# A change to a kernel

A Trainium2 kernel in raw Bass. Each change is traced through the code before it is run; then its result is given, and at the end why.

## The inputs

From the reference program:

~~~python
kernel_name = 'mk_lm_tower_d1_tok_ids2048_r4_e46c6d'
~~~

The reference program's inputs, by name, type and shape:

~~~text
x: int32 [16, 256]
L0_tok_emb_table: float32 [128, 512]
L0_tok_norm_weight: float32 [512]
L0_tok_proj_weight: float32 [512, 512]
L0_attn_Wq: float32 [512, 512]
L0_attn_Wk: float32 [512, 512]
L0_attn_Wv: float32 [512, 512]
L0_attn_Wo: float32 [512, 512]
L0_attn_gamma: float32 [32]
L0_attn_beta: float32 [32]
L0_ffn_SU_ug: float32 [512]
L0_ffn_SU_dp: float32 [2048]
L0_ffn_Wscale_ug: float32 [4096]
L0_ffn_Wscale_dp: float32 [512]
L0_ffn_W_up: float32 [2048, 512]
L0_ffn_W_gate: float32 [2048, 512]
L0_ffn_W_down: float32 [512, 2048]
~~~

## The kernel

This version passes the check below. Parts that the changes do not touch are left out, as marked.

~~~python
from contextlib import ExitStack
import concourse.bass as bass
from concourse import mybir
ALU = mybir.AluOpType
ACT = mybir.ActivationFunctionType
AX = mybir.AxisListType
F32 = mybir.dt.float32
F16 = mybir.dt.float16
I32 = mybir.dt.int32
U32 = mybir.dt.uint32
P = 128
SLOTS = 32
# ... lines 13 to 15 left out
TINY = 1e-30
EXPONENT = 0x7F800000
RING = 3
# ... lines 19 to 22 left out
WO_SQUARES_AT = (4, 5, 6, 7)
# ... lines 24 to 37 stand in the diff
SLOTS0 = 18
def units_before(s):
    return [UNIT_AT.index(s)] if s in UNIT_AT else []
def units_beside(s):
    return [TURNED + 2 * s, TURNED + 2 * s + 1] if s < UNITS_BESIDE else []
def down_squares(s):
    first = sum(DOWN_SQUARES[:s])
# ... lines 45 to 52 stand in the diff
          w_up, w_gate, w_down, c_square, c_half, c_column, out):
    VOCAB, D = emb.shape
    BATCH, SEQ = x.shape
    DH = gamma.shape[0]
    H = D // DH
    INTER = w_up.shape[0]
    DC = D // P
    FT = INTER // P
    T = 512
    NB = BATCH * SEQ // T
    QUADS = H // 4
    GROUPS = 2 * INTER // 512
    UNITS = GROUPS * DC
# ... lines 66 to 68 left out
    x_rows = x.rearrange("(n s) t -> n (s t)", s=2)
    x_cols = x.rearrange("(n s) (c p) -> n p (s c)", s=2, p=P)
    out_rows = out.rearrange("(n s) (c p) d -> n (s c) p d", s=2, p=P)
# ... lines 72 to 76 left out
    with ctx:
        def sb(name, shape, dt=F32):
            return ctx.enter_context(nc.sbuf_tensor(name, shape, dt))
# ... lines 80 to 85 stand in the diff
        val = sb("val", [P, 2, H, DH + 1], F16)
        wo_t = sb("wo_t", [P, 2, DC, D], F16)
        c16 = sb("c16", [P, 640], F16)
        ident16, cum0, cum1 = c16[:, 0:128], c16[:, 128:384], c16[:, 384:512]
        iota_row = c16[:, 512:640]
# ... lines 91 to 93 left out
        eps_col, iota_col = ccol[:, 0:2], ccol[:, 2:3]
        hid = sb("hid", [P, 2, FT, T], F16)
        xT = sb("xT", [P, 2, DC, T], F16)
        h1 = sb("h1", [P, 2, 4, D])
        oT = sb("oT", [P, QUADS, 2, T], F16)
        prod = sb("prod", [P, 2, T])
# ... lines 100 to 109 stand in the diff
        sg = sb("sg", [P, T])
        x16 = sg[:, :].bitcast(F16).rearrange("p (l d) -> p l d", l=2)
        a32 = sb("a32", [P, T])
        h_row = sb("h_row", [P, D])
        o_out = [a32, a32, a32, h_row]
# ... lines 115 to 131 left out
        HID = [words(hid[:, i // 2, 8 * (i % 2):8 * (i % 2) + 8, :].rearrange("p a b -> p (a b)")) for i in range(4)]
        GU = [words(wgu[:, n, :, :, :, :].rearrange("p a b c d -> p (a b c d)")) for n in range(GROUPS)]
        WD = [words(wd[:, i, :, :, :, :].rearrange("p q a b c -> p (q a b c)")) for i in range(DC)]
        OT, XT = [words(t[:, :, :, :].rearrange("p a b c -> p (a b c)")) for t in (oT, xT)]
# ... lines 136 to 141 left out
        qk2, ones = XT[:, 0:1024], late[:, 1664:1792]
# ... lines 143 to 150 left out
        p16_odd = hid[:, 0, 0:8, :].rearrange("p (l j) t -> p l j t", l=2)
        ident, hada = late[:, 1536:1664], late[:, 1664:1792]
        ss, rn, rnp, inv = [late[:, 1792 + 32 * i:1824 + 32 * i] for i in range(4)]
        eb, eb2, ssd, st4, red, ssw = [late[:, 1920 + 16 * i:1936 + 16 * i] for i in range(6)]
        banks = [ctx.enter_context(nc.psum_tensor(f"bank{i}", [P, 512], F32)) for i in range(8)]
        GATE, UP = banks[0:2], banks[2:4]
        Y = banks[0:4]
        PICK = banks[4:6]
# ... lines 159 to 167 stand in the diff
        names = """c_land e_land nw_land p_land w_land0 w_land1 w_land2 w_land3 par_land h_stored
        gu_land0 gu_land1 gu_land2 gu_land3 gu_land4 gu_land5 gu_land6 gu_land7 d_land0 d_land1 d_land2 d_land3
# ... lines 170 to 173 left out
        feat_ready score_ready a_sq a_hi a_lo v_hi v_lo wo_hi wo_lo wo_scale wo_sum
        wv_sq wv_ss wv_diag wo_sq pow_asked pow_given qk_turned qk_copied
# ... lines 176 to 181 stand in the diff
        flip_ready xc_done xhada_ready xThi_done xT_done
        gate_ready up_ready silu_done a_done ah_done al_done y_ready y_done y_last_done""".split()
        S = {n: sem(n) for n in names}
# ... lines 185 to 188 left out
        def unit_raw(x):
            if x < UNITS:
# ... lines 191 to 209 stand in the diff
            if x < TURNED:
                return S["st_lo"], x + 1
            return turning(x), 16 * ((x - TURNED) // RING + 1)
# ... lines 213 to 219 stand in the diff
        block = ctx.enter_context(nc.Block())
        @block.sync
        def _(sp):
# ... lines 223 to 248 left out
            sp.wait_ge(S["qk_ready"], 1)
# ... lines 250 to 259 stand in the diff
                nc.sync.dma_start(ids_c[:, :], x_cols[n, :, :]).then_inc(S["idc_land"], 16)
            def unit_turn(x):
                if x < UNITS:
                    sp.wait_ge(S["st_low"], x - TURNED + 1)
                else:
                    sp.wait_ge(S["st_lo"], x - UNITS + TURNED + 1)
                nc.sync.dma_start_transpose(unit_home(x), stage_of(x).rearrange("p l d -> p (l d)"))\
                    .then_inc(turning(x), 16)
            def o_turn(n, q):
                if q == 0:
                    sp.wait_ge(S["wo_ready"], 4 * n)
                sp.wait_ge(S["ol_done"], QUADS * n + q + 1)
                nc.sync.dma_start_transpose(oT[:, q, :, :].rearrange("p l (m t) -> p (l m) t", t=P),
                                            o16.rearrange("p l d -> p (l d)")).then_inc(S["oT_land"], 16)
            def x_turn(n, m):
                sp.wait_ge(S["xl_done"], 4 * n + m + 1)
# ... lines 276 to 309 stand in the diff
        def _(pool):
# ... lines 311 to 350 left out
            def product(n, h):
                if h < H:
                    pool.wait_ge(S["ph_done"], H * n + h + 1)
                    pair_of_head = p_pair(n, h)
# ... lines 355 to 360 stand in the diff
                    q = sums_at.index(s)
                    pool.wait_ge(S["oh_done"], QUADS * n + q + 1)
# ... lines 363 to 376 left out
            def feed(b, s):
                if s < FT:
                    pool.wait_ge(S["ah_done"], FT * b + s + 1)
                    nc.gpsimd.tensor_tensor(hid[:, 1, s, :], a32[:, :], hid[:, 0, s, :], ALU.subtract)\
                        .then_inc(S["al_done"], 1)
            def row_power(m):
                pool.wait_ge(S["ve_done"], m + 1)
# ... lines 384 to 389 stand in the diff
                if s == 10:
# ... lines 391 to 398 left out
            def pair(b, s):
                if s:
                    product(b + 1, s)
                feed(b, s)
                if s == 0:
# ... lines 404 to 409 stand in the diff
                product(1, s)
                attend(1, s)
                if s == BOUND_BESIDE + 1:
# ... lines 413 to 420 stand in the diff
        @block.vector
        def _(dve):
# ... lines 423 to 449 left out
            def unit_low(x):
# ... lines 451 to 456 left out
                else:
                    nc.vector.scalar_tensor_tensor(stage_of(x)[:, 1, :], unit_raw(x), unit_scale(x), stage_of(x)[:, 0, :],
# ... lines 459 to 465 stand in the diff
                    dve.wait_ge(S["d_mix"], k)
                link(nc.vector.tensor_tensor(v[:, :, 1, :], v[:, :, 0, :], v[:, :, 1, :], ALU.subtract))
                nc.vector.scalar_tensor_tensor(v[:, :, 0, :], v[:, :, 0, :], 2.0, v[:, :, 1, :], ALU.mult, ALU.subtract)\
# ... lines 469 to 481 stand in the diff
                e, e2 = eb[:, c], eb2[:, c]
# ... lines 483 to 504 left out
            def fit_scale():
# ... lines 506 to 512 left out
                link(nc.vector.tensor_tensor(gl[:, 12:13], gl[:, 12:13], gl[:, 8:9], ALU.mult))
# ... lines 514 to 530 stand in the diff
            dve.wait_ge(S["hada16_ready"], 1)
            link(nc.vector.memset(ones, 1.0))
# ... lines 533 to 618 left out
# ... lines 619 to 631 stand in the diff
                for k in range(2):
                    z = HEADS[k][:, :, DH:DH + 1].rearrange("p (m h) a -> p m (h a)", m=2)
                    last = nc.vector.tensor_tensor(zr[:, 2 * k:2 * k + 2, :], z,
# ... lines 635 to 651 left out
            def xT_low(n, m):
                dve.wait_ge(S["xThi_done"], 4 * n + m + 1)
                c = slice(m * P, (m + 1) * P)
                nc.vector.tensor_tensor(xT[:, 1, :, c], PICK[1][:, :].rearrange("p (k t) -> p k t", t=P), xT[:, 0, :, c],
                                        ALU.subtract).then_inc(S["xT_done"], 1)
            def row_of(n, m):
                return h1[:, n % 2, m, :] if isinstance(n, int) else h1[:, bass.ds(n % 2, 1), m, :].rearrange("p a d -> p (a d)")
            def row_sum(n, m):
                i = 4 * n + m
# ... lines 661 to 666 stand in the diff
# ... lines 667 to 697 left out
            def tail():
                for m in range(4):
# ... lines 700 to 713 left out
                    if m == 3:
# ... lines 715 to 720 stand in the diff
                if s < FT:
                    i = FT * b + s
                    dve.wait_ge(S["silu_done"], i + 1)
                    dve.wait_ge(S["up_ready"], i + 1)
                    if s:
                        dve.wait_ge(S["al_done"], i)
                    nc.vector.scalar_tensor_tensor(a32[:, :], bank[:, :], kap[:, s:s + 1], sg[:, :],
                                                   ALU.mult, ALU.mult).then_inc(S["a_done"], 1)
            def finish(b, m):
                i = 4 * b + m
                dve.wait_ge(S["y_ready"], i + 1)
                if m:
                    dve.wait_ge(S["stored"], 16 * i)
                nc.vector.scalar_tensor_tensor(o_out[m][:, :], Y[m][:, :], k_d,
                                               h1[:, bass.ds(b % 2, 1), m, :].rearrange("p a d -> p (a d)"),
                                               ALU.mult, ALU.add).then_inc(S["y_done" if m < 3 else "y_last_done"], 1)
            att_low(0)
            att_low(1)
            for s in range(SLOTS0):
# ... lines 740 to 757 left out
                if s == 9:
# ... lines 759 to 782 stand in the diff
                    bound_low(1)
# ... lines 784 to 787 left out
                if s == FIT_BESIDE + 1:
                    bound_low(2)
                if s == FIT_BESIDE + 2:
# ... lines 791 to 797 stand in the diff
# ... lines 798 to 813 left out
        def _(act):
            squares = {}
            def square_sum(dst, src, name, unused=sg[:, :], **kw):
                if squares:
                    act.wait_ge(S[squares["last"]], squares[squares["last"]])
                squares[name] = squares.get(name, 0) + 1
                squares["last"] = name
                out = unused if len(src.shape) == 2 else unused.rearrange("p (k d) -> p k d", d=src.shape[2])
                nc.scalar.activation(out, src, ACT.Square, accum_out=dst, **kw).then_inc(S[name], 1)
            def copy(dst, src, **kw):
                return nc.scalar.activation(dst, src, ACT.Copy, **kw)
            def gu_square(n, i):
# ... lines 826 to 829 left out
                square_sum(ss[:, column(n) + i:column(n) + i + 1], raw[n][:, i, :], "gu_ss",
                           unused=sg[:, :] if n < 4 else HID[1][:, 0:512])
            def down_square(j, i):
# ... lines 833 to 839 stand in the diff
                    act.wait_ge(S["turned"], x + 1)
                    copy(wgu[:, n, i, 0, :, :].rearrange("p k f -> p (k f)"), TURN[x % 3][:, :]).then_inc(S["st_hi"], 1)
# ... lines 842 to 846 left out
                if x < UNITS:
                    act.wait_ge(S["gu_scaled"], x // 8 + 1)
                    copy(unit_raw(x), unit_raw(x), scale=unit_scale(x)).then_inc(S["st_scaled"], 1)
# ... lines 850 to 856 stand in the diff
# ... lines 857 to 910 left out
            def product(n, s):
                if s == 0 and not first(n):
                    act.wait_ge(S["count_ready"], n + 1)
                    act.wait_ge(S["p_done"], H * n)
                    copy(cnt[:, :], COUNT[:, :]).then_inc(S["count_copied"], 1)
# ... lines 916 to 923 stand in the diff
            def head_high(n, q):
                act.wait_ge(S["o_done"], QUADS * n + q + 1)
                if not first(n) and not (isinstance(n, int) and q == 0):
                    act.wait_ge(S["oT_land"], 16 * (QUADS * (n - 1) + q))
# ... lines 928 to 972 left out
            def down_unit(v):
# ... lines 974 to 981 stand in the diff
                    i = FT * b + s
                    act.wait_ge(S["gate_ready"], i + 1)
# ... lines 984 to 989 stand in the diff
# ... lines 990 to 1005 left out
# ... lines 1006 to 1025 stand in the diff
            act.wait_ge(S["stored"], 64)
            with act.Fori(1, NB - 1) as b:
                for s in range(SLOTS):
# ... lines 1029 to 1041 left out
        def _(pe):
# ... lines 1043 to 1050 left out
            def split_mm(dst, w, v, first, final):
                mm(dst, w[0], v[0], start=first, stop=False)
                mm(dst, w[0], v[1], start=False, stop=False)
                return mm(dst, w[1], v[0], start=False, stop=final)
# ... lines 1055 to 1061 left out
            def unit_turn(x):
                n, i = unit_place(x)
                ring_wait(x)
                pe.wait_ge(S["st_diag"], x + 1)
                turn(TURN[x % 3], lambda k: raw[n][:, i, k * P:(k + 1) * P], lambda k: unit_diag[x % 4], S["turned"])
            def wo_turn(k):
                ring_wait(TURNED + k)
# ... lines 1069 to 1082 stand in the diff
            def small_unit(u):
# ... lines 1084 to 1114 left out
            for i in range(2):
                pe.wait_ge(S["t_copied"], 8 + 4 * i)
                for k in range(DC):
                    last = mm(QKV[i][:, :], xTf[:, k * P:(k + 1) * P], small_t[1 + i][:, k, :],
                              start=(k == 0), stop=(k == DC - 1))
                last.then_inc(S["qk_ready"], 1)
# ... lines 1121 to 1128 stand in the diff
            count(0, COUNT0)
# ... lines 1130 to 1149 left out
            def wo_sum():
                pe.wait_ge(S["prm_copied"], 1)
                pe.wait_ge(S["wo_scale"], 1)
                mm(SUMS[:, 0:2], ones, st4[:, 4:6], start=True, stop=True).then_inc(S["wo_sum"], 1)
            def attend(n, s):
                if s == 0 and not first(n):
# ... lines 1156 to 1171 stand in the diff
                if s in heads_at:
                    q = heads_at.index(s)
                    pe.wait_ge(S["pl_done"], H * n + 4 * q + 4)
# ... lines 1175 to 1214 left out
            def x_mix(n, m):
# ... lines 1216 to 1219 left out
# ... lines 1220 to 1225 stand in the diff
                if m == 0 and first(n):
                    pe.wait_ge(S["oT_done"], QUADS)
# ... lines 1228 to 1248 left out
            def feed_half(s, half, bank, done):
                n, i = 2 * (s // 4) + half, s % 4
                for k in range(DC):
# ... lines 1252 to 1257 stand in the diff
                    pe.wait_ge(S["al_done"], FT * b + 4 * part + 4)
                    if part == 0:
                        pe.wait_ge(S["silu_done"], FT * b + FT - 1)
# ... lines 1261 to 1282 stand in the diff
            for s in range(SLOTS0):
# ... lines 1284 to 1290 left out
                if s in WO_UNIT_AT:
# ... lines 1292 to 1334 stand in the diff
        "L0_attn_Wo", "L0_attn_gamma", "L0_attn_beta", "L0_ffn_SU_ug", "L0_ffn_SU_dp", "L0_ffn_Wscale_ug",
# ... lines 1336 to 1345 left out
    half = np.concatenate([ident, causal[:P], causal[P:, P:], np.tile(np.arange(P), (P, 1))], axis=1)
# ... lines 1347 to 1365 left out
~~~

## The check

Each version is built for the chip and then run in the instruction-level simulator with its race detector on. The run must end, and the outputs must be finite and agree with the reference within bounds. A version can fail by a data race, a semaphore race, a deadlock, NaN or inf, wrong values, a read of memory that it has not written, or a refusal by the build. The simulator fills memory that was never written with NaN and refuses most reads of bytes that still belong to an earlier tile. The race detector takes semaphore waits and drains, with what follows from them, as order. Queue order serves between TensorE's matmuls and transposes, except in the row-tile case below; on another engine it does not order a compute instruction's write after an earlier compute instruction's read, whatever the distance. It also counts as data races, when nothing orders them, two engines on one PSUM bank and 32-partition quadrant, reads included; two matmuls from different row tiles of one tiling mode into one bank and quadrant; and two Pool instructions in which different Q7 cores both read or both write the same 16 partitions, the cores being counted from each operand's start partition. A wait on an engine's compute instruction covers its earlier compute instructions. Most reads of SBUF or PSUM bytes last written under another tensor's name are refused, padding included.

## Change 1, to the kernel above

~~~diff
--- before.py
+++ after.py
@@ -24,14 +24,22 @@
 WO_UNIT_AT = (13, 14, 15, 16)
 DOWN_SQUARES = (3, 3, 3, 3, 2, 2)
 BOUND_BESIDE, FIT_BESIDE = 1, 6
-MIX_BESIDE = (2, 2, 3, 3, 4, 4, 5, 5, 6, 6, 7, 7, 8, 8, 9, 9)
-SPLIT_BESIDE = (10, 10, 10, 11, 11, 11, 12, 12, 12, 13, 13, 13, 14, 14, 14, 15)
+MIXED_BEFORE = 4
+MIX_BESIDE = (1, 2, 3, 4, 5, 6, 7, 8, 9, 10, 11, 12)
+SPLIT_BESIDE = (9, 10, 11, 13, 13, 13, 14, 14, 14, 15, 15, 15, 16, 16, 17, 18)
+HADA_BESIDE = (10, 11, 12, 14, 14, 15, 15, 16, 16, 17, 18, 18, 19, 20, 21, 22)
 DOWN_ORDER = (3, 2, 0, 1)
 SUMS_AT = (4, 8, 12, 15)
 ROWS_AT = (17, 19, 21, 23)
 WO_AT = (18, 20, 22, 24)
 X_LOW_AT = (20, 22, 24, 26)
 X_MIX_AT = (23, 25, 27, 29)
+FETCH_AT = {0: ((1, 0), (1, 1)), 1: ((1, 2), (1, 3)), 3: ((2, 0), (2, 1)), 4: ((2, 2), (2, 3)),
+            7: ((3, 0), (3, 1)), 8: ((3, 2), (3, 3))}
+NEXT_AT = (12, 14, 18, 25)
+NEXT_AT0 = (11, 13, 15, 17)
+P_TURN_AT = {0: ((1, 0), (1, 1)), 1: ((1, 2), (1, 3)), 5: ((2, 0), (2, 1), (2, 2), (2, 3)),
+             9: ((3, 0), (3, 1), (3, 2), (3, 3))}
 HEADS_AT0 = (4, 8, 12, 16)
 O_AT0 = (5, 9, 13, 16)
 O_FLIP_AT0 = (6, 10, 14, 17)
@@ -45,8 +53,12 @@
     return range(first, first + DOWN_SQUARES[s]) if s < len(DOWN_SQUARES) else ()
 def down_splits(s):
     return [v for v in range(16) if SPLIT_BESIDE[v] == s]
-def down_third(s, i):
-    return down_splits(s - 1)[i:i + 1]
+def down_hadas(s):
+    return [v for v in range(16) if HADA_BESIDE[v] == s]
+def fetched(n, q, m):
+    if q == 0:
+        return 0, 4 * (n - 1) + m
+    return 1 + m, 3 * (n - 1) + q - 1
 def first(n):
     return isinstance(n, int) and n == 0
 def tower(nc, x, emb, norm_w, proj_w, wq, wk, wv, wo, gamma, beta, su_ug, su_dp, wsc_ug, wsc_dp,
@@ -80,6 +92,7 @@
         def sem(name):
             return ctx.enter_context(nc.semaphore(name))
         h_table = nc.dram_tensor("h_table", [VOCAB, D], F32, kind="Internal").ap()
+        att_tables = [nc.dram_tensor(f"att_table{q}", [VOCAB, 8 * P], F16, kind="Internal").ap() for q in range(QUADS)]
         wgu = sb("wgu", [P, GROUPS, 4, 2, DC, P], F16)
         wd = sb("wd", [P, DC, FT // 4, 2, 4, P], F16)
         att = sb("att", [P, 2, H, P], F16)
@@ -100,10 +113,16 @@
         x_mid = prod[:, 0, :]
         xn16 = prod[:, 1, :].bitcast(F16)
         p16 = sb("p16", [P, 2, 4, T], F16)
-        onehot = p16[:, 1, 3, :].rearrange("p (c v) -> p c v", c=4)
+        onehot0 = p16[:, 1, 3, :].rearrange("p (c v) -> p c v", c=4)
         cnt = sb("cnt", [P, T])
         onehotT = sb("onehotT", [P, T], F16)
+        onehot = onehotT[:, :].rearrange("p (c v) -> p c v", c=4)
+        p_even = att[:, :, :, :].rearrange("p l h v -> p (l h v)").rearrange("p (l j t) -> p l j t", l=2, j=4)
+        PB = [p_even, p16]
         ids_b = sb("ids_b", [P, T], I32)
+        stages = [ids_b[:, :].bitcast(F16)]
+        stages += [hid[:, l, f:f + 2, :].rearrange("p a b -> p (a b)") for f in (FT - 2, FT - 4) for l in range(2)]
+        ids_p = sb("ids_p", [P, 4], I32)
         ids_c = sb("ids_c", [P, 4], I32)
         ids_f = sb("ids_f", [P, 4])
         wide = sb("wide", [P, D])
@@ -159,9 +178,10 @@
         COUNT = banks[7]
         HEADS = [banks[6 + i][:, 0:8 * (DH + 1)].rearrange("p (i d) -> p i d", d=DH + 1) for i in range(2)]
         WOUT = banks[6:8]
-        GATE0, UP0, D_HADA = [banks[0], banks[1]] * 4 + [banks[0]] * 8, banks[2], [banks[3], banks[1]]
+        D_HADA = banks[4:6]
         COUNT0 = banks[2]
         SUMS = banks[3]
+        BOUND = [banks[3], banks[4], banks[4]]
         TURN_SMALL = [banks[4], banks[5], banks[0], banks[1]] * 3 + [banks[0], banks[3]] * 2
         TURN = banks[0:3]
         VT, PROJ, QKV, QK_TURN, SCORE = banks[6], banks[7], [banks[7], banks[6], banks[1]], banks[4:6], banks[4:8]
@@ -176,6 +196,7 @@
         gu_ss gu_rn gu_pow gu_scaled turned st_diag st_scaled st_hi st_lo st_low turn_land0 turn_land1 turn_land2
         d_ss d_mix sc_ready bound_asked bound_sum bound_low bound_pow bound_done
         d_hada d_hi d_lo oT_land xn_land
+        tab_stored idp_land pg_land0 pg_land1 pg_land2 pg_land3 pg_land4 pt_land0 pt_land1 pt_land2 pt_land3 pt_land4 ps_done
         onehotT_ready onehot_ready count_ready count_copied picked p_done ph_done pl_done
         heads_ready den_done rden_done o_done oh_done ol_done o_flipped oT_done
         wo_ready h1_done bn_done mv_done ve_done rstd_done xs_done xa_done xm_done xh_done xl_done
@@ -191,19 +212,19 @@
                 n, i = unit_place(x)
                 return raw[n][:, i, :]
             v = x - UNITS
-            return WD[DOWN_ORDER[v // 4]][:, 512 * (v % 4):512 * (v % 4) + 512]
+            return WD[DOWN_ORDER[v % 4]][:, 512 * (v // 4):512 * (v // 4) + 512]
         def unit_scale(x):
             if x < UNITS:
                 n, i = unit_place(x)
                 return rn[:, column(n) + i:column(n) + i + 1]
-            dt = DOWN_ORDER[(x - UNITS) // 4]
+            dt = DOWN_ORDER[(x - UNITS) % 4]
             return wsd_s[:, dt:dt + 1]
         def unit_home(x):
             if x < UNITS:
                 n, i = unit_place(x)
                 return wgu[:, n, i, :, :, :].rearrange("p l k f -> p (l k) f")
             v = x - UNITS
-            return wd[:, DOWN_ORDER[v // 4], v % 4, :, :, :].rearrange("p l f d -> p (l f) d")
+            return wd[:, DOWN_ORDER[v % 4], v // 4, :, :, :].rearrange("p l f d -> p (l f) d")
         def turning(x):
             return S[f"turn_land{(x - TURNED) % RING}"]
         def landed(x):
@@ -213,7 +234,9 @@
         def stage_of(x):
             return stage[(x - TURNED) % RING]
         def p_pair(n, h):
-            return p16_odd if first(n) and h // 4 % 2 else p16
+            if first(n):
+                return p16_odd if h // 4 % 2 else p16
+            return PB[h // 4 % 2]
         def pair_columns(v, g):
             return v[:, :].rearrange("p (w c) -> p w c", w=2)[:, :, 4 * g:4 * g + 4]
         ctx.enter_context(nc.allow_non_contiguous_dma(reason="short columns"))
@@ -250,10 +273,26 @@
             down_load(0)
             sp.wait_ge(S["qk_ready"], 2)
             down_load(1)
-            def load_ids_rows(n):
+            def store_tables():
+                sp.wait_ge(S["a_lo"], 4)
+                for q in range(QUADS):
+                    nc.sync.dma_start(att_tables[q].rearrange("t (l h v) -> t l h v", l=2, v=P),
+                                      att[:, :, 4 * q:4 * q + 4, :]).then_inc(S["tab_stored"], 16)
+            def load_gather_ids(n):
                 sp.wait_ge(S["c_land"], 16)
-                sp.wait_ge(S["onehotT_ready"], n)
-                nc.sync.dma_start(ids_b[:, :], x_rows[n:n + 1, :].broadcast_to([P, T])).then_inc(S["ids_land"], 16)
+                nc.sync.dma_start(ids_p[:, :], x_cols[n, :, :]).then_inc(S["idp_land"], 16)
+            def p_turn(n, q, m):
+                way, g = fetched(n, q, m)
+                sp.wait_ge(S[f"pg_land{way}"], 16 * g + 16)
+                if n == 1 and q == 0 and m == 0:
+                    sp.wait_ge(S["tab_stored"], 64)
+                    sp.wait_ge(S["picked"], H)
+                if n == 1 and q == 1 and m == 0:
+                    sp.wait_ge(S["heads_ready"], QUADS)
+                elif m == 0 and (n, q) != (1, 0):
+                    sp.wait_ge(S["heads_ready"], QUADS * n + q - 1)
+                nc.sync.dma_start_transpose(PB[q % 2][:, :, :, m * P:(m + 1) * P].rearrange("p l j t -> p (l j) t"),
+                                            stages[way]).then_inc(S[f"pt_land{way}"], 16)
             def load_ids_columns(n):
                 sp.wait_ge(S["c_land"], 16)
                 sp.wait_ge(S["hrow_land"], 64 * n)
@@ -276,34 +315,67 @@
                 sp.wait_ge(S["xhada_ready"], 4 * n + m)
                 nc.sync.dma_start_transpose(xn16.rearrange("p (k t) -> p k t", t=P),
                                             x16.rearrange("p l d -> p (l d)")).then_inc(S["xn_land"], 16)
-            def block_io(b):
-                if b + 1 < NB:
-                    if b:
-                        for q in range(QUADS):
-                            o_turn(b + 1, q)
-                    x_turn(b + 1, 0)
+            def store(b, m):
+                sp.wait_ge(S["c_land"], 16)
+                if m < 3:
+                    sp.wait_ge(S["y_done"], 3 * b + m + 1)
+                else:
+                    sp.wait_ge(S["y_last_done"], b + 1)
+                nc.sync.dma_start(out_rows[b, m, :, :], o_out[m][:, :]).then_inc(S["stored"], 16)
+            def last_unit_turns(s):
+                for v in down_splits(s):
+                    unit_turn(UNITS + v)
+            def first_block():
+                for s in range(SUMS_AT[3] + 1):
+                    for x in units_beside(s) + [UNITS + v for v in down_splits(s)]:
+                        unit_turn(x)
+                    for q, m in P_TURN_AT.get(s, ()):
+                        p_turn(1, q, m)
+                    if s == 10:
+                        load_gather_ids(2)
+                    if s in (13, 15):
+                        p_turn(2, 0, (s - 13) // 2)
+                    if s in SUMS_AT:
+                        o_turn(1, SUMS_AT.index(s))
+                for s in (16, 17, 18):
+                    last_unit_turns(s)
+                p_turn(2, 0, 2)
                 for m in range(4):
-                    if b + 2 < NB and m == 2:
-                        load_ids_rows(b + 2)
-                    if b + 2 < NB and m == 3:
-                        load_ids_columns(b + 2)
-                    sp.wait_ge(S["c_land"], 16)
+                    x_turn(1, m)
+                p_turn(2, 0, 3)
+                load_ids_columns(2)
+                for m in range(4):
+                    store(0, m)
+            def block_io(b, n):
+                for q in range(QUADS):
+                    for m in range(4):
+                        if q < 3:
+                            p_turn(n, q + 1, m)
+                        elif n < NB - 1 and m < 2:
+                            p_turn(n + 1, 0, m)
+                    if q == 2 and n < NB - 1:
+                        load_gather_ids(n + 1)
+                    o_turn(n, q)
+                if n < NB - 1:
+                    p_turn(n + 1, 0, 2)
+                x_turn(n, 0)
+                for m in range(4):
+                    if m == 3 and n < NB - 1:
+                        p_turn(n + 1, 0, 3)
+                        load_ids_columns(n + 1)
+                    store(b, m)
                     if m < 3:
-                        sp.wait_ge(S["y_done"], 3 * b + m + 1)
-                    else:
-                        sp.wait_ge(S["y_last_done"], b + 1)
-                    nc.sync.dma_start(out_rows[b, m, :, :], o_out[m][:, :]).then_inc(S["stored"], 16)
-                    if b + 1 < NB and m < 3:
-                        x_turn(b + 1, m + 1)
-            load_ids_rows(1)
+                        x_turn(n, m + 1)
+            load_gather_ids(1)
+            store_tables()
             load_ids_columns(1)
-            for s in range(SUMS_AT[3] + 1):
-                for x in units_beside(s) + [UNITS + v for v in down_splits(s)]:
-                    unit_turn(x)
-                if s in SUMS_AT:
-                    o_turn(1, SUMS_AT.index(s))
-            for b in range(NB):
-                block_io(b)
+            for m in range(4):
+                p_turn(1, 0, m)
+            first_block()
+            for b in range(1, NB - 1):
+                block_io(b, b + 1)
+            for m in range(4):
+                store(NB - 1, m)
             sp.wait_ge(S["stored"], 16 * 4 * NB)
             sp.wait_ge(S["h_stored"], 16)
         @block.gpsimd
@@ -355,6 +427,29 @@
                     nc.gpsimd.tensor_tensor(pair_of_head[:, 1, h % 4, :], prod[:, h % 2, :], pair_of_head[:, 0, h % 4, :],
                                             ALU.subtract)\
                         .then_inc(S["pl_done"], 1)
+            def gather(n, q, m):
+                way, g = fetched(n, q, m)
+                pool.wait_ge(S["h_stored"], 16)
+                pool.wait_ge(S["idp_land"], 16 * n)
+                if first(n - 1) and q == 0 and m == 0:
+                    pool.wait_ge(S["tab_stored"], 64)
+                    pool.wait_ge(S["onehotT_ready"], 1)
+                if q == 1 and m == 0:
+                    if first(n - 1):
+                        pool.wait_ge(S["t_ready"], 20)
+                        pool.wait_ge(S["feat_ready"], 2)
+                    else:
+                        pool.wait_ge(S["y_ready"], 4 * n - 4)
+                if not (first(n - 1) and (q == 1 or q == 0 and m == 0)):
+                    pool.wait_ge(S[f"pt_land{way}"], 16 * g)
+                nc.gpsimd.indirect_dma_start(stages[way], None, att_tables[q],
+                                             bass.IndirectOffsetOnAxis(ids_p[:, m:m + 1].bitcast(U32), axis=0))\
+                    .then_inc(S[f"pg_land{way}"], 16)
+            def fetch(n, s):
+                for q, m in FETCH_AT.get(s, ()):
+                    gather(n, q, m)
+                if s in NEXT_AT and n < NB - 1:
+                    gather(n + 1, 0, NEXT_AT.index(s))
             def attend(n, s):
                 sums_at, wo_at = (O_AT0, ()) if first(n) else (SUMS_AT, WO_AT)
                 if s in sums_at:
@@ -384,6 +479,8 @@
                 power(rstd[:, m:m + 1], ve[:, m:m + 1]).then_inc(S["rstd_done"], 1)
             for s in range(SLOTS0):
                 product(0, s)
+                if s in NEXT_AT0:
+                    gather(1, 0, NEXT_AT0.index(s))
                 attend(0, s)
                 if s == 6:
                     pair_power(1)
@@ -404,6 +501,7 @@
                     product(b + 1, s)
                 attend(b + 1, s)
             for s in range(SLOTS):
+                fetch(1, s)
                 feed(0, s)
                 for x in units_beside(s):
                     unit_low(x)
@@ -413,8 +511,9 @@
                     bound_power(1)
                 if s == FIT_BESIDE + 1:
                     bound_power(2)
-            with pool.Fori(1, NB - 1) as b:
+            for b in range(1, NB - 1):
                 for s in range(SLOTS):
+                    fetch(b + 1, s)
                     pair(b, s)
             for s in range(SLOTS):
                 feed(NB - 1, s)
@@ -459,7 +558,9 @@
                                                    ALU.mult, ALU.subtract).then_inc(S["st_lo"], 1)
             def down_mix(k):
                 dt = DOWN_ORDER[k // 4]
-                if k % 4 == 0:
+                if k == 0:
+                    dve.wait_ge(S["d_land3"], 16)
+                if k % 4 == 0 and k >= MIXED_BEFORE:
                     dve.wait_ge(S["d_ss"], k + 4)
                 v = halves(WD[dt], P << k % 4)
                 if k % 4:
@@ -469,13 +570,13 @@
                     .then_inc(S["d_mix"], 1)
             def down_unit(v):
                 dve.wait_ge(S["d_hi"], v + 1)
-                w = wd[:, DOWN_ORDER[v // 4], v % 4, :, :, :].rearrange("p l f d -> p l (f d)")
-                half = v % 4 // 2
+                w = wd[:, DOWN_ORDER[v % 4], v // 4, :, :, :].rearrange("p l f d -> p l (f d)")
+                half = v // 8
                 nc.vector.scalar_tensor_tensor(w[:, 1, :], D_HADA[v % 2][:, :], s_w[:, half:half + 1], w[:, 0, :],
                                                ALU.mult, ALU.subtract).then_inc(S["d_lo"], 1)
             def bound_low(i):
                 dve.wait_ge(S["bound_sum"], i + 1)
-                nc.vector.tensor_scalar(red[:, 4 + i:5 + i], SUMS[:, i:i + 1], TINY, None, ALU.max)\
+                nc.vector.tensor_scalar(red[:, 4 + i:5 + i], BOUND[i][:, i:i + 1], TINY, None, ALU.max)\
                     .then_inc(S["bound_low"], 1)
             def half_terms(i):
                 c, cu = slice(8 * i, 8 * i + 8), slice(FT + 8 * i, FT + 8 * i + 8)
@@ -514,17 +615,19 @@
                 link(nc.vector.reciprocal(gl[:, 15:16], gl[:, 12:13]))
                 nc.vector.tensor_scalar(k_d, gl[:, 15:16], 2.0 ** -24 / INTER ** 0.5, None, ALU.mult).then_inc(S["bound_done"], 1)
             def ids(n):
-                dve.wait_ge(S["ids_land"], 16 * (n + 1))
-                dve.wait_ge(S["picked"], H * n)
-                nc.vector.tensor_scalar(onehotT[:, :], ids_b[:, :], iota_col, None, ALU.is_equal)\
-                    .then_inc(S["onehotT_ready"], 1)
+                if first(n):
+                    dve.wait_ge(S["ids_land"], 16)
+                    nc.vector.tensor_scalar(onehotT[:, :], ids_b[:, :], iota_col, None, ALU.is_equal)\
+                        .then_inc(S["onehotT_ready"], 1)
+                else:
+                    dve.wait_ge(S["picked"], H)
+                    dve.wait_ge(S["count_ready"], n)
                 dve.wait_ge(S["idc_land"], 16 * (n + 1))
                 dve.wait_ge(S["onehot_ready"], 2 * n)
                 nc.vector.tensor_copy(ids_f[:, :], ids_c[:, :]).then_inc(S["onehot_ready"], 1)
                 dve.wait_ge(S["onehot_ready"], 2 * n + 1)
-                dve.wait_ge(S["heads_ready"], QUADS * n)
                 for c in range(4):
-                    last = nc.vector.tensor_scalar(onehot[:, c, :], iota_row, ids_f[:, c:c + 1], None, ALU.is_equal)
+                    last = nc.vector.tensor_scalar((onehot0 if first(n) else onehot)[:, c, :], iota_row, ids_f[:, c:c + 1], None, ALU.is_equal)
                 last.then_inc(S["onehot_ready"], 1)
             dve.wait_ge(S["c_land"], 16)
             nc.vector.tensor_copy(hada16[:, :], hada).then_inc(S["hada16_ready"], 1)
@@ -619,13 +722,30 @@
             def product(n, s):
                 if s < H:
                     i = H * n + s
-                    dve.wait_ge(S["picked"], i + 1)
-                    if s == 0:
-                        dve.wait_ge(S["count_copied"], n + 1)
-                    if not (isinstance(n, int) and i < 2):
+                    if first(n):
+                        dve.wait_ge(S["picked"], i + 1)
+                        if s == 0:
+                            dve.wait_ge(S["count_copied"], 1)
+                        if s >= 2:
+                            dve.wait_ge(S["pl_done"], i - 1)
+                        nc.vector.tensor_tensor(prod[:, s % 2, :], PICK[s % 2][:, :], cnt[:, :], ALU.mult)\
+                            .then_inc(S["p_done"], 1)
+                    else:
+                        halves_of = p_pair(n, s)
+                        if s % 4 == 0:
+                            for m in range(4) if s else (3,):
+                                way, g = fetched(n, s // 4, m)
+                                dve.wait_ge(S[f"pt_land{way}"], 16 * g + 16)
+                        if s == 1:
+                            dve.wait_ge(S["xhada_ready"], 4 * n)
                         dve.wait_ge(S["pl_done"], i - 1)
-                    nc.vector.tensor_tensor(prod[:, s % 2, :], PICK[s % 2][:, :], cnt[:, :], ALU.mult)\
-                        .then_inc(S["p_done"], 1)
+                        nc.vector.tensor_tensor(prod[:, s % 2, :], halves_of[:, 0, s % 4, :], halves_of[:, 1, s % 4, :], ALU.add)\
+                            .then_inc(S["ps_done"], 1)
+                        if s == 0:
+                            dve.wait_ge(S["count_copied"], n + 1)
+                        dve.wait_ge(S["ps_done"], i - H + 1)
+                        nc.vector.tensor_tensor(prod[:, s % 2, :], prod[:, s % 2, :], cnt[:, :], ALU.mult)\
+                            .then_inc(S["p_done"], 1)
             def head_rows(n, q):
                 i = QUADS * n + q
                 dve.wait_ge(S["heads_ready"], i + 1)
@@ -661,6 +781,10 @@
                 dve.wait_ge(S["wo_ready"], i + 1)
                 dve.wait_ge(S["hrow_land"], 64 if first(n) else 16 * (i + 1))
                 row = row_of(n, m)
+                if isinstance(n, int) and n == 1 and m < RING:
+                    dve.wait_ge(*landed(UNITS + 13 + m))
+                if isinstance(n, int) and n == 1 and m == RING:
+                    dve.wait_ge(S["bound_done"], 1)
                 nc.vector.scalar_tensor_tensor(row, WOUT[m % 2][:, :], k_o, row if first(n) else h_row[:, :], ALU.mult, ALU.add)\
                     .then_inc(S["h1_done"], 1)
                 dve.wait_ge(S["par_land"], PARAMS)
@@ -715,6 +839,7 @@
                         pair_norm(3)
                 xT_low(0, 2)
                 x_low(0, 3)
+                down_mix(MIXED_BEFORE - 1)
                 xT_low(0, 3)
                 pair_scale(3)
             def feed(b, s, bank):
@@ -759,24 +884,24 @@
                     wo_total()
                 if s == 11:
                     wo_fit()
+            for k in range(MIXED_BEFORE - 1):
+                down_mix(k)
             tail()
             for s in range(SLOTS):
                 if s == 0:
                     ids(1)
                 else:
                     product(1, s)
-                feed(0, s, UP0)
+                feed(0, s, UP[s % 2])
+                for v in down_hadas(s - 1):
+                    down_unit(v)
                 for v in down_splits(s):
                     unit_low(UNITS + v)
-                for v in down_third(s, 0) + down_third(s, 1):
-                    down_unit(v)
                 if s == 0:
                     product(1, s)
-                if s in (20, 24, 28):
-                    finish(0, (s - 20) // 4)
+                if s > FT + 12:
+                    finish(0, s - FT - 13)
                 attend(1, s)
-                for v in down_third(s, 2):
-                    down_unit(v)
                 if s == BOUND_BESIDE:
                     half_terms(1)
                 if s == BOUND_BESIDE + 1:
@@ -791,7 +916,7 @@
                     fit_scale()
                 for k, at in enumerate(MIX_BESIDE):
                     if at == s:
-                        down_mix(k)
+                        down_mix(MIXED_BEFORE + k)
             finish(0, 3)
             with dve.Fori(1, NB - 1) as b:
                 for s in range(SLOTS):
@@ -833,7 +958,10 @@
                 dt = DOWN_ORDER[j]
                 if i == 0:
                     act.wait_ge(S[f"d_land{dt}"], 16)
-                square_sum(ssd[:, 4 * dt + i:4 * dt + i + 1], WD[dt][:, 512 * i:512 * i + 512], "d_ss", unused=HID[1][:, 0:512])
+                    if j == 0:
+                        act.wait_ge(S["d_mix"], MIXED_BEFORE)
+                square_sum(ssd[:, 4 * dt + i:4 * dt + i + 1], WD[dt][:, 512 * i:512 * i + 512], "d_ss", unused=HID[1][:, 0:512],
+                           **({"scale": 2.0 ** (-0.5 * MIXED_BEFORE)} if j == 0 else {}))
             def unit_high(x):
                 if x < TURNED:
                     n, i = unit_place(x)
@@ -850,7 +978,7 @@
                     act.wait_ge(S["st_scaled"], x - TURNED + 1)
                     copy(stage_of(x)[:, 0, :], unit_raw(x)).then_inc(S["st_hi"], 1)
                 else:
-                    act.wait_ge(S["d_mix"], 4 * ((x - UNITS) // 4) + 4)
+                    act.wait_ge(S["d_mix"], 4 * min(x - UNITS, 3) + 4)
                     act.wait_ge(S["bound_done"], 1)
                     copy(stage_of(x)[:, 0, :], unit_raw(x), scale=unit_scale(x)).then_inc(S["st_hi"], 1)
             for dst, src in ((c16[:, :], c_half), (ccol[:, :], c_column), (gb[:, 0:DH], rows(gamma, DH)),
@@ -916,8 +1044,6 @@
                 if s < H:
                     i = H * n + s
                     act.wait_ge(S["p_done"], i + 1)
-                    if s % 4 == 0 and not first(n):
-                        act.wait_ge(S["heads_ready"], QUADS * n + s // 4)
                     if s % 4 == 0 and s >= 8 and first(n):
                         act.wait_ge(S["heads_ready"], s // 4 - 1)
                     copy(p_pair(n, s)[:, 0, s % 4, :], prod[:, s % 2, :]).then_inc(S["ph_done"], 1)
@@ -974,8 +1100,8 @@
                 act.wait_ge(S["d_hada"], v + 1)
                 if v == 0:
                     act.wait_ge(S["bound_done"], 1)
-                half = v % 4 // 2
-                copy(wd[:, DOWN_ORDER[v // 4], v % 4, 0, :, :].rearrange("p f d -> p (f d)"), D_HADA[v % 2][:, :],
+                half = v // 8
+                copy(wd[:, DOWN_ORDER[v % 4], v // 4, 0, :, :].rearrange("p f d -> p (f d)"), D_HADA[v % 2][:, :],
                      scale=s_w[:, half:half + 1]).then_inc(S["d_hi"], 1)
             def feed(b, s, bank, between=()):
                 if s < FT:
@@ -984,6 +1110,9 @@
                     nc.scalar.activation(sg[:, :], bank[:, :], ACT.Silu, scale=sc[:, s:s + 1]).then_inc(S["silu_done"], 1)
             def feed_high(b, s):
                 if s < FT:
+                    if s == FT - 4 and not (isinstance(b, int) and b == NB - 1):
+                        for way in range(1, 5):
+                            act.wait_ge(S[f"pt_land{way}"], 48 * (b + 1))
                     act.wait_ge(S["a_done"], FT * b + s + 1)
                     copy(hid[:, 0, s, :], a32[:, :]).then_inc(S["ah_done"], 1)
             for s in range(SLOTS0):
@@ -1006,20 +1135,16 @@
             for s in range(SLOTS):
                 if s == 8:
                     act.wait_ge(S["sc_ready"], 2)
-                feed(0, s, GATE0[s] if s < FT else None)
+                feed(0, s, GATE[s % 2])
                 for x in units_beside(s):
                     unit_high(x)
-                for v in down_third(s, 0):
-                    down_unit(v)
-                feed_high(0, s)
-                for v in down_third(s, 1):
+                for v in down_hadas(s - 1):
                     down_unit(v)
                 for v in down_splits(s):
                     unit_high(UNITS + v)
+                feed_high(0, s)
                 product(1, s)
                 attend(1, s)
-                for v in down_third(s, 2):
-                    down_unit(v)
                 for i in down_squares(s):
                     down_square(i // 4, i % 4)
             act.wait_ge(S["y_ready"], 4)
@@ -1069,14 +1194,14 @@
                 turn(TURN[(TURNED + k) % 3], lambda i: small_raw[4][:, i, k * P:(k + 1) * P], None, S["t_ready"])
             def bound_sum(i):
                 pe.wait_ge(S["bound_asked"], i + 1)
-                mm(SUMS[:, i:i + 1], ones, st4[:, 8 + i:9 + i], start=True, stop=True).then_inc(S["bound_sum"], 1)
+                mm(BOUND[i][:, i:i + 1], ones, st4[:, 8 + i:9 + i], start=True, stop=True).then_inc(S["bound_sum"], 1)
             def down_hada(v):
                 if v > 1:
                     pe.wait_ge(S["d_lo"], v - 1)
                 if v == 0:
                     pe.wait_ge(S["bound_low"], 3)
                 pe.wait_ge(*landed(UNITS + v))
-                w = wd[:, DOWN_ORDER[v // 4], v % 4, :, :, :].rearrange("p l f d -> p l (f d)")
+                w = wd[:, DOWN_ORDER[v % 4], v // 4, :, :, :].rearrange("p l f d -> p l (f d)")
                 mm(D_HADA[v % 2][:, :], hada16[:, :], w[:, 0, :], start=True, stop=False)
                 mm(D_HADA[v % 2][:, :], hada16[:, :], w[:, 1, :], start=False, stop=True).then_inc(S["d_hada"], 1)
             pe.wait_ge(S["c_land"], 16)
@@ -1121,8 +1246,9 @@
             def count(n, bank):
                 for i in range(2):
                     c = SEQ * i
-                    mm(bank[:, c:c + SEQ], onehot[:, 2 * i, :], cum0, start=True, stop=False)
-                    last = mm(bank[:, c + P:c + SEQ], onehot[:, 2 * i + 1, :], cum1, start=False, stop=True)
+                    tokens = onehot0 if first(n) else onehot
+                    mm(bank[:, c:c + SEQ], tokens[:, 2 * i, :], cum0, start=True, stop=False)
+                    last = mm(bank[:, c + P:c + SEQ], tokens[:, 2 * i + 1, :], cum1, start=False, stop=True)
                 last.then_inc(S["count_ready"], 1)
             pe.wait_ge(S["par_land"], PARAMS)
             pe.wait_ge(S["onehot_ready"], 2)
@@ -1156,16 +1282,13 @@
                     pe.wait_ge(S["onehot_ready"], 2 * n + 2)
                     pe.wait_ge(S["h1_done"], 4 * n)
                     count(n, COUNT)
-                for h in (0, 1) if s == 0 else (s + 1,) if s + 1 < H else ():
-                    i = H * n + h
+                for h in () if not first(n) else (0, 1) if s == 0 else (s + 1,) if s + 1 < H else ():
                     if h == 0:
-                        pe.wait_ge(S["onehotT_ready"], n + 1)
-                    if first(n) and h < 4:
+                        pe.wait_ge(S["onehotT_ready"], 1)
+                    if h < 4:
                         pe.wait_ge(S["a_lo"], h + 1)
-                    if h < 2 and not first(n):
-                        pe.wait_ge(S["xT_done"], 4 * n)
-                    if not (isinstance(n, int) and i < 2):
-                        pe.wait_ge(S["p_done"], i - 1)
+                    if h >= 2:
+                        pe.wait_ge(S["p_done"], h - 1)
                     mm(PICK[h % 2][:, :], att[:, 0, h, :], onehotT[:, :], start=True, stop=False)
                     mm(PICK[h % 2][:, :], att[:, 1, h, :], onehotT[:, :], start=False, stop=True).then_inc(S["picked"], 1)
                 heads_at, wo_at, mix_at = (HEADS_AT0, (), ()) if first(n) else (SUMS_AT, WO_AT, X_MIX_AT)
@@ -1220,6 +1343,8 @@
                 pe.wait_ge(S["xT_done"], 4 * n + m)
                 if first(n) and m == 0:
                     pe.wait_ge(S["hada16_ready"], 1)
+                if n == 1 and m == 0:
+                    pe.wait_ge(S["d_lo"], 16)
                 mm(PICK[1][:, :], hada16[:, :], xn16[:, 0:512], start=True, stop=False)
                 mm(PICK[1][:, :], hada16[:, :], xn16[:, 512:1024], start=False, stop=True).then_inc(S["xhada_ready"], 1)
             def wo_rows(n, m):
@@ -1252,6 +1377,13 @@
                     last = split_mm(bank[:, :], [wgu[:, n, i, l, k, :] for l in range(2)],
                                     [xT[:, l, k, :] for l in range(2)], k == 0, k == DC - 1)
                 last.then_inc(done, 1)
+            def down_rows(b, m, part):
+                c = slice(m * P, m * P + P)
+                for f in range(4 * part, 4 * part + 4):
+                    last = split_mm(Y[m][:, :].rearrange("p (a d) -> p a d", d=P), [hid[:, l, f, c] for l in range(2)],
+                                    [wd[:, :, f // 4, l, f % 4, :] for l in range(2)], f == 0, f == FT - 1)
+                if part == 3:
+                    last.then_inc(S["y_ready"], 1)
             def feed_down(b, s):
                 m, part = (s - FT) // 4, (s - FT) % 4
                 if m == 0:
@@ -1261,22 +1393,28 @@
                         pe.wait_ge(S["a_done"], FT * b + FT - 1)
                 if m == 1 and part == 0:
                     pe.wait_ge(S["a_done"], FT * b + FT)
-                c = slice(m * P, m * P + P)
-                for f in range(4 * part, 4 * part + 4):
-                    last = split_mm(Y[m][:, :].rearrange("p (a d) -> p a d", d=P), [hid[:, l, f, c] for l in range(2)],
-                                    [wd[:, :, f // 4, l, f % 4, :] for l in range(2)], f == 0, f == FT - 1)
-                if part == 3:
-                    last.then_inc(S["y_ready"], 1)
+                down_rows(b, m, part)
+            def feed_down_by_parts(s):
+                part, m = (s - FT) // 4, (s - FT) % 4
+                if m == 0:
+                    pe.wait_ge(S["al_done"], 4 * part + 4)
+                    pe.wait_ge(S["d_lo"], 4 * part + 4)
+                if part == 0:
+                    pe.wait_ge(*((S["silu_done"], FT - 1 + m) if m < 2 else (S["a_done"], FT - 3 + m)))
+                down_rows(0, m, part)
             def feed(b, s):
                 if s < FT:
                     i = FT * b + s
                     if s == 0:
                         pe.wait_ge(S["xT_done"], 4 * b + 4)
-                    if s == 1 and isinstance(b, int):
-                        pe.wait_ge(S["y_last_done"], b)
+                        pe.wait_ge(S["y_done"], 3 * b - 2)
                     if s >= 2:
                         pe.wait_ge(S["a_done"], i - 1)
                     feed_half(s, 0, GATE[s % 2], S["gate_ready"])
+                    if s == 0:
+                        pe.wait_ge(S["y_done"], 3 * b)
+                    if s == 1:
+                        pe.wait_ge(S["y_last_done"], b)
                     feed_half(s, 1, UP[s % 2], S["up_ready"])
                 else:
                     feed_down(b, s)
@@ -1292,43 +1430,32 @@
                     wo_turn(WO_UNIT_AT.index(s))
             tail()
             for s in range(SLOTS):
+                now = down_hadas(s)
                 if s < FT:
                     if s == 0:
                         pe.wait_ge(S["xT_done"], 4)
                         pe.wait_ge(S["wo_lo"], 4)
+                    if s == 1:
+                        pe.wait_ge(S["bound_low"], 1)
                     if s >= 2:
-                        pe.wait_ge(S["silu_done"], s - 1 if s < 9 else s)
+                        pe.wait_ge(S["a_done"], s - 1)
                     pe.wait_ge(*landed(2 * s))
-                    feed_half(s, 0, GATE0[s], S["gate_ready"])
-                    for v in down_third(s, 0):
-                        down_hada(v)
+                    feed_half(s, 0, GATE[s % 2], S["gate_ready"])
                     if s == BOUND_BESIDE + 1:
                         bound_sum(1)
                     if s == FIT_BESIDE + 1:
                         bound_sum(2)
-                    if s:
-                        pe.wait_ge(S["a_done"], s)
                     pe.wait_ge(*landed(2 * s + 1))
-                    feed_half(s, 1, UP0, S["up_ready"])
-                    for v in down_third(s, 1):
-                        down_hada(v)
+                    feed_half(s, 1, UP[s % 2], S["up_ready"])
                 else:
-                    if s == FT:
-                        pe.wait_ge(S["silu_done"], FT)
-                    for v in down_third(s, 0) + down_third(s, 1):
-                        down_hada(v)
-                    if s < FT + 4:
-                        pe.wait_ge(S["d_lo"], 13 + s - FT)
-                    feed_down(0, s)
+                    feed_down_by_parts(s)
+                for v in now:
+                    down_hada(v)
                 attend(1, s)
-                for v in down_third(s, 2):
-                    down_hada(v)
-            pe.wait_ge(S["y_done"], 3)
-            with pe.Fori(1, NB - 1) as b:
+            for b in range(1, NB - 1):
                 for s in range(SLOTS):
                     feed(b, s)
                     attend(b + 1, s)
-                pe.wait_ge(S["y_done"], 3 * b + 3)
             for s in range(SLOTS):
                 feed(NB - 1, s)
 _INS = ["x", "L0_tok_emb_table", "L0_tok_norm_weight", "L0_tok_proj_weight", "L0_attn_Wq", "L0_attn_Wk", "L0_attn_Wv",
~~~

### Trace

1. The hunks in order.
- Constants: new slot tables, `FETCH_AT`, `NEXT_AT`, `P_TURN_AT`, `down_hadas`, `fetched`.
- `att_tables` in DRAM; `onehot` moves into `onehotT`; `PB = [p_even (bytes of att), p16]`; `stages` = `ids_b` plus four slices of `hid`; `ids_p`.
- Banks: `D_HADA = banks[4:6]`, `BOUND` = banks 3, 4, 4; `GATE0` and `UP0` removed.
- Semaphores: `tab_stored`, `idp_land`, `pg_land*`, `pt_land*`, `ps_done`.
- Down units indexed `v % 4`, `v // 4`; `p_pair` uses `PB`.
- SP: table stores, `p_turn`, `first_block`, new `block_io`.
- Pool: `gather`, `fetch`; `Fori` unrolled.
- DVE: `down_mix` early, `ids`, `product` sums the halves, `row_sum` waits, block 0 order.
- ACT: scaled squares, `d_mix` wait, `heads_ready` wait dropped, `pt_land` waits in `feed_high`.
- PE: `BOUND`, `count`, picks for n=0 only, `d_lo` wait, `feed_down_by_parts`, `y_done` waits, unrolled loop.

2. Shapes. `stage` halves and `WD` columns of 512, with `DOWN_ORDER` of 4, give D=512, DC=4. SLOTS=32 with `s - FT` spanning 16 gives FT=16. `P_TURN_AT` gives QUADS=4, H=16. `att` holds 2·16·128 = 4096 f16, viewed as 2×4×512. Each stage is 1024 f16 (`ids_b` 512 i32; `hid` two rows of 512), matching a table row of 8·128. GROUPS=8, UNITS=32. `tab_stored` totals 4·16 = 64, as waited.

3. Way counts. Way 0: g = 4(n−1)+m. `gather` waits `pt_land0 >= 16g`, `p_turn` waits `pg_land0 >= 16g+16`, so one DMA is in flight per semaphore. Ways 1 to 4: n=1 gives g = 0, 1, 2; n=2 gives 3, 4, 5. After q=3 of block n, `pt_land` = 48n, matching ACT's `48 * (b + 1)`. DVE at s=0 waits only m=3 of way 0; the chain gather m+1 after turn m orders the earlier three. Counts agree.

4. Can a gather overwrite live `hid`? Stages 1 to 4 are `hid[:, l, 14:16]` and `hid[:, l, 12:14]`. Gather (n,1,0) waits `y_ready >= 4n−4`, the end of block n−2's down matmuls, and later gathers follow on Pool's sequencer. ACT rewrites `hid[:,0,12]` only after all four `pt_land` waits; Pool's `hid[:,1,s]` write follows `ah_done`. For n=1 the earlier tenants of those `HID` bytes are covered by `t_ready >= 20` and `feat_ready >= 2`; their layout is left out.

5. Is `PB` overwritten while read? Turn (n,q) into `PB[q%2]` waits `heads_ready >= 4n+q−1`, which is the heads of (n,q−2); for q=0 it is (n−1,2), the last user of `PB[0]`. Turn (1,0,0) waits `tab_stored 64` and `picked 16`, the readers of `att`. Turn (1,1,0) waits `heads_ready 4`, after block 0's use of `p16` and of `onehot0` by PE. ACT's write of the high half follows `p_done`, which follows the `pt_land` waits, so the dropped `heads_ready` wait is replaced.

6. `ids_p`. `load_gather_ids(n+1)` is issued after `p_turn(n,3,0..3)`, each of which waited on its gather's completion, so block n's index reads are done; in `first_block` s=10 follows s=9. `idp_land` is 16n. Two transposing streams? All transposes issue from SP; the Trainium skill, "DMA: Bandwidth & Descriptors", counts those as one stream.

7. Is there a cycle through SP in block 0? SP at s=9: `unit_turn(UNITS+0)` needs `st_lo` from DVE slot 9 (after `product(1,9)`, which needs turns (1,2,*), issued at s=5). Then turns (1,3,*) need `heads_ready 6` (PE slot 8) and gathers at Pool slots 7, 8. At s=13 three unit turns precede `p_turn(2,0,0)`; Pool waits `pt_land0 >= 80` at slot 14 before `feed(0,14)`. DVE slot 13 splits need `feed(0,13)`, which needs `al_done` of s=12 from Pool slot 12, earlier. Pool slot 18 needs `p_turn(2,0,1)` at s=15, after DVE slot 15's splits; those need `al_done` of s=14 and stage slots freed by earlier turns. Pool slot 25 needs `p_turn(2,0,2)`, after DVE slot 18. No loop forms here.

8. `d_mix` against splits. `unit_high(UNITS+v)` waits 4, 8, 12, 16. Mix counts reach 4+s at the end of DVE slot s: 8 at slot 4, 12 at slot 8, 16 at slot 12. Splits v=1, 2, 3 sit at slots 10, 11, 13, each later. `down_mix(4)` at slot 1 needs `d_ss 8`; squares run 3 per slot, the eighth at ACT slot 2. ACT slot 2 first runs `feed_high(0,2)`, which waits `a_done >= 3`. That comes from DVE `feed(0,2)` at DVE slot 2.

9. The order on DVE. Slot 1 runs `product(1,1)`, `feed(0,1)`, `attend`, `half_terms(1)`, then `down_mix(MIXED_BEFORE + 0)`, with k=4. The lines are `if k % 4 == 0 and k >= MIXED_BEFORE: dve.wait_ge(S["d_ss"], k + 4)`, so DVE stops at the end of slot 1 until `d_ss >= 8`. `feed(0,2)`, the source of the third `a_done`, comes after it.

10. The order on ACT. `down_squares`: slot 0 gives i=0..2, slot 1 gives 3..5, slot 2 gives 6..8. `d_ss` is 6 after slot 1. In slot 2 the order is `feed`, `unit_high`, `feed_high(0,2)` with `act.wait_ge(S["a_done"], FT * b + s + 1)` = 3, and only at the end `down_square`. On these lines ACT waits on DVE slot 2 and DVE waits on ACT's end of slot 2.

11. Test against the passing code. There `MIX_BESIDE` began (2, 2, 3, 3, 4, ...): k=0 at slot 2 needed `d_ss 4` (ACT slot 1), and k=4 at slot 4 needed 8, both behind their squares. That matches the printed slot-wise count and shows the old squares ran in this loop. Could `DOWN_SQUARES` have been altered, or squares added earlier? It stands unchanged as context, sums to 16, and the diff adds no other `down_square` call. `square_sum` raises `d_ss` by 1 per call, and only `down_square` names it. The loop header `for s in range(SLOTS):` opens the hunk at line 1006, and `down_squares(s)` is `range(first, first + DOWN_SQUARES[s])`, so slot 2 holds squares 6, 7, 8. The value 8 needs i=7, in slot 2.

12. The other `d_ss` waits of `down_mix`. k=8 runs at slot 5 and needs 12 (ACT slot 3); k=12 at slot 9 needs 16 (slot 5); both are comfortable. Only k=4 is early. Its slot is the index check: `enumerate(MIX_BESIDE)` gives k=0, at=1, so `down_mix(4)` at s=1. ACT's `feed_high` was before the squares in the old order too, and remains there. No other engine increments `a_done`. The cycle stands: DVE slot 1 → `d_ss 8` → ACT slot 2 tail → `a_done 3` → DVE slot 2.

13. Anything earlier? Early `down_mix(0..2)` waits `d_land3`; `down_load(3)` lies in left-out lines. ACT's j=0 squares wait `d_mix 4`, given in `tail`. Bank 3: UP[1] at s=1 waits `bound_low 1`, after `BOUND[0]` is read. Gather (1,0,0) writes `ids_b` after `onehotT_ready 1`. `ids(1)` writes `onehotT` after `picked 16`. PE's `y_done >= 3b−2` is 1 at b=1. The only new SBUF tensor, `ids_p`, holds 16 bytes per partition. The gather issues from GpSimd into SBUF without a cast, which is legal.

14. Weighing. The new accesses met before block 0's slot 2 close on printed waits. The cycle of steps 9 to 12 holds on every schedule and uses only printed lines; it would fail only if left-out lines raised `d_ss` beforehand, which the total of 16 squares makes unlikely. A race in the unseen prologue could come first but is not shown. The forecast is a deadlock at DVE's `d_ss >= 8` wait.

Verdict before the run: it deadlocks (chance of passing: 5 in 100).

### Result

The version deadlocked.

~~~text
DeadlockException: Deadlock detected!
simulate(): machine quiescent with 20 timeline(s) still parked — deadlock:
  core 0 I-114: parked on SemWait { wait: SyncWait { sync_type: semaphore, id: 170, ant_name: Some("st_low"), wait_mode: sem_ge_imm, wait_value: Some(5), wait_reg: None }, receive_overhead_ns: 0 }
  core 0 I-2727: parked on SemWait { wait: SyncWait { sync_type: semaphore, id: 174, ant_name: Some("d_ss"), wait_mode: sem_ge_imm, wait_value: Some(8), wait_reg: None }, receive_overhead_ns: 7 }
  core 0 I-4086: parked on SemWait { wait: SyncWait { sync_type: semaphore, id: 235, ant_name: Some("a_done"), wait_mode: sem_ge_imm, wait_value: Some(3), wait_reg: None }, receive_overhead_ns: 8 }
  core 0 I-5483: parked on SemWait { wait: SyncWait { sync_type: semaphore, id: 235, ant_name: Some("a_done"), wait_mode: sem_ge_imm, wait_value: Some(3), wait_reg: None }, receive_overhead_ns: 12 }
[cut]
~~~

## Trying a fix

Steps 9 and 10 found this: the `d_ss` 8 line is DVE's `down_mix(4)`, an `a_done` 3 line ACT's `feed_high(0, 2)`. Shifting every entry would strand the splits at slot 13, which need `d_mix` 16, so only the first moves, to slot 2.

~~~diff
--- before.py
+++ after.py
@@ -26,5 +26,5 @@
 BOUND_BESIDE, FIT_BESIDE = 1, 6
 MIXED_BEFORE = 4
-MIX_BESIDE = (1, 2, 3, 4, 5, 6, 7, 8, 9, 10, 11, 12)
+MIX_BESIDE = (2, 2, 3, 4, 5, 6, 7, 8, 9, 10, 11, 12)
 SPLIT_BESIDE = (9, 10, 11, 13, 13, 13, 14, 14, 14, 15, 15, 15, 16, 16, 17, 18)
 HADA_BESIDE = (10, 11, 12, 14, 14, 15, 15, 16, 16, 17, 18, 18, 19, 20, 21, 22)
~~~

DVE now issues `feed(0, 2)` before waiting for `d_ss` 8, so ACT gets `a_done` 3 and reaches squares 6 and 7 at the end of its slot 2. Mix counts from slot 2 on are unchanged: 8, 12 and 16 by slots 4, 8 and 12. The main risk is a race or another wait in the reordered down units, gathers or shared banks that the early deadlock hid. Chance of passing: 62 in 100.

The patched version passed the check.

The pass confirms that the early `d_ss` wait was the block, and the later reordering that the forecast feared raised nothing in the check; the patched version was not run on a chip. The patch cures the fault and keeps the wait. It gives up `down_mix(4)` in slot 1, so slot 2 holds two mixes. Moving squares 6 and 7 into ACT slot 1 through `DOWN_SQUARES` is another place to mend, untested.

## Why change 1 failed

Each engine runs its own instruction stream in program order, so a wait holds back everything issued behind it. A wait placed in a slot must therefore be met by work that the other engine reaches without anything still behind that wait. The old `MIX_BESIDE` kept this rule by placing k=4 two slots after the eighth square.

A chip would hang too (not run): the Trainium skill, "Debugging Trainium Hangs", names unsatisfiable semaphore waits as a cause.

The trace in hindsight. Steps 9 and 10 decided it, and both hold. The result settles the doubts of steps 11 and 14: left-out lines did not lift `d_ss` to 8, and no race was reported before the stop. Step 2 inferred D, FT and H from constants; step 4 (earlier tenants of `HID`) and step 13 (`down_load(3)`) rested on left-out lines. The failing run never reached the later slots and blocks of steps 3 to 7; the patched version ran through them with the same gather, turn and `pt_land` lines, and the check found no deadlock or race there.

To carry over. When a slot table moves a waiting instruction earlier in a hand-scheduled loop, count in which slot the producing engine reaches the waited value, and check whether that engine first waits, directly or through a third engine, on something the moved instruction's engine issues only afterwards.
